# Gated cross-attention followed by a top-two mixture-of-experts feed-forward layer

A Trainium2 kernel in Tile, and a series of changes to it. Each change is traced through the code, then its result is given.

Eight groups of 512 tokens pass through cross-attention: TensorE forms queries, scores, value products and projections in PSUM, and VectorE and ScalarE move the results into SBUF tiles, many of which share the tags "group" and "hidden". Routed tokens are entered into a DRAM table, and `run_slots`, a generator interleaved with the attention, loads tokens and expert weights per slot, runs `hidden`, and runs `combine` one slot later. `combine` scales its sums into the slot's own input place and scatters them into the output, with accumulating DMAs except in slot `NA + OFTEN - 1`. Tile orders accesses to tiles and hands out slots at first writes. Explicit dependencies order the DRAM rows, and `pinned` keeps chosen instructions in program order.

## The inputs

The reference program's inputs, by name, type and shape:

~~~text
x: float32 [4, 1024, 256]
ctx_1024: float32 [4, 64, 256]
g_xattn: float32 [1]
g_ffn: float32 [1]
L0_xattn_w_qs: float32 [16, 256, 64]
L0_xattn_w_ks: float32 [16, 256, 64]
L0_xattn_w_vs: float32 [16, 256, 64]
L0_xattn_w_proj: float32 [256, 1024]
L0_xattn_b_proj: float32 [256]
L0_ffn_gate_w: float32 [8, 256]
L0_ffn_w1: float32 [8, 256, 1024]
L0_ffn_w2: float32 [8, 1024, 256]
~~~

## The kernel

This version passes the check below. Parts that the changes do not touch are left out, as marked.

~~~python
from contextlib import ExitStack, nullcontext
import concourse.bass as bass
import concourse.tile as tile
from concourse import mybir
from concourse._compat import with_exitstack
from concourse.masks import make_identity
F32 = mybir.dt.float32
I32 = mybir.dt.int32
AF = mybir.ActivationFunctionType
ALU = mybir.AluOpType
AX = mybir.AxisListType
PSUM = bass.MemoryType.PSUM
P = 128
EPS = 1e-5
NOWHERE = 1 << 20
@with_exitstack
def kernel_body(
    ctx: ExitStack,
    tc: tile.TileContext,
    x: bass.AP,
    context: bass.AP,
    g_xattn: bass.AP,
# ... lines 23 to 32 left out
):
    nc = tc.nc
    B, L, D = x.shape
    M = context.shape[1]
    H, _, DK = w_qs.shape
    E, _, F = w1.shape
    assert (D, M, DK, H % 2, F % P) == (256, 64, 64, 0, 0)
    T = 4
    G = T * P
    NG = B * L // G
    GB = L // G
    NP = H // 2
    NC = D // P
    NF = F // P
    N = B * L
    S = 2 * P
    NS = (2 * N + E * (S - 1)) // S
    SPARE = NS - 2 * N // S
    HG = NG // 2
    NA = -(-(2 * HG * G - E * (S - 1)) // S)
    NB = NS - NA
    SIXES, FIVES = 6, 5
    NW = SIXES + FIVES
    OFTEN, RARELY = 20, 22
    HALF = P // 2
    SPAN = N + 6 * HALF
    BEHIND = 12 * S
    Q = 32
    RW = D + 8
    const = ctx.enter_context(tc.tile_pool(name="const", bufs=1))
    blocks = ctx.enter_context(tc.tile_pool(name="blocks", bufs=1))
    shares = {"group": 8, "weight": 7, "hidden": 2}
    soft = ctx.enter_context(tc.tile_pool(name="soft", bufs=2))
    npool = ctx.enter_context(tc.tile_pool(name="n", bufs=3))
    rows = ctx.enter_context(tc.tile_pool(name="rows", bufs=2))
    work = ctx.enter_context(tc.tile_pool(name="work", bufs=3))
    routed = ctx.enter_context(tc.tile_pool(name="routed", bufs=6))
    small = ctx.enter_context(tc.tile_pool(name="small", bufs=3))
    ps2 = ctx.enter_context(tc.tile_pool(name="ps2", bufs=2, space=PSUM))
    ps1 = ctx.enter_context(tc.tile_pool(name="ps1", bufs=4, space=PSUM))
    def block(shape, name, share):
        return blocks.tile(shape, F32, tag=share, bufs=shares[share], name=name)
    def bank(name, spare=False):
        if spare:
            return ps2.tile([P, 2, 512], F32, tag="ps2", name=name)[:, 0]
        return ps1.tile([P, 512], F32, tag="ps1", name=name)
    xf = x.rearrange("b l d -> (b l) d").rearrange("(g t p) d -> g p t d", p=P, t=T)
    of = out.rearrange("b l d -> (b l) d").rearrange("(g t p) d -> g p t d", p=P, t=T)
    ctx_sb = soft.tile([P, NC, D], F32, tag="pr", name="ctx_sb")
# ... lines 82 to 84 left out
    dram = ctx.enter_context(tc.tile_pool(name="dram", bufs=1, space=bass.MemoryType.DRAM))
    table_rows = E * SPAN + BEHIND
    table = dram.tile([table_rows, RW], F32, tag="table", name="table")
    outf = out.rearrange("b l d -> (b l) d")
    kept = [const.tile([P, T * RW], F32, tag=f"x{g}", name=f"x{g}") for g in range(NG)]
# ... lines 90 to 93 left out
    def later(load):
        for first in first_loads:
            tc.add_manual_dep(
                load.ins,
                first.ins.name,
                mybir.DependencyInfo(mybir.DependencyClass.Sync, mybir.DependencyReason.DATA),
                reason="in turn",
            )
        return load
    def load_heads(w, name, queues, share, heads_of):
        t = block([P, NC, H, DK], name, share)
        def load(heads):
            return [
                later(
                    queue.dma_start(
                        t[:, c, heads], w[heads, c * P : (c + 1) * P, :].rearrange("h p k -> p h k")
                    )
                )
                for c, queue in enumerate(queues)
            ]
# ... lines 114 to 129 left out
    bias = const.tile([P, D], F32, tag="bias", name="bias")
    nc.sync.dma_start(bias, b_proj.partition_broadcast(P))
    tg = const.tile([P, 2], F32, tag="tg", name="tg")
    nc.sync.dma_start(tg[:, 0:1], g_xattn.partition_broadcast(P))
    nc.sync.dma_start(tg[:, 1:2], g_ffn.partition_broadcast(P))
    W = P // T
    gw = const.tile([P, NC, W], F32, tag="gw", name="gw")
# ... lines 137 to 145 left out
    ident = const.tile([P, P], F32, tag="ident", name="ident")
# ... lines 147 to 149 left out
    eps = const.tile([P, 1], F32, tag="eps", name="eps")
    nc.vector.memset(eps, EPS)
    power = const.tile([P, 1], F32, tag="power", name="power")
    nc.vector.memset(power, -0.5)
    before = const.tile([P, E, E], F32, tag="before", name="before")
# ... lines 155 to 157 left out
    earlier = const.tile([P, P], F32, tag="earlier", name="earlier")
# ... lines 159 to 162 left out
    ones = const.tile([P, P], F32, tag="ones", name="ones")
    nc.gpsimd.memset(ones, 1.0)
    start_row = const.tile([P, E], F32, tag="start_row", name="start_row")
    nc.gpsimd.iota(start_row, pattern=[[SPAN, E]], base=0, channel_multiplier=0, allow_small_or_imprecise_dtypes=True)
    token = const.tile([P, N // P], I32, tag="token", name="token")
    nc.gpsimd.iota(token, pattern=[[P, N // P]], base=0, channel_multiplier=1)
    edge = const.tile([1, N // HALF + 1], F32, tag="edge", name="edge")
    nc.gpsimd.iota(edge, pattern=[[HALF, N // HALF + 1]], base=0, channel_multiplier=0, allow_small_or_imprecise_dtypes=True)
    slot_no = const.tile([1, NB], F32, tag="slot_no", name="slot_no")
    nc.gpsimd.iota(slot_no, pattern=[[1, NB]], base=0, channel_multiplier=0, allow_small_or_imprecise_dtypes=True)
    next_expert = const.tile([1, 3 * E], F32, tag="next_expert", name="next_expert")
# ... lines 174 to 176 left out
    second_half = const.tile([P, 1], I32, tag="second_half", name="second_half")
    nc.gpsimd.memset(second_half, 0)
    nc.gpsimd.memset(second_half[HALF:], 1)
    taken = const.tile([P, E], F32, tag="taken", name="taken")
# ... lines 181 to 186 left out
    empty = const.tile([P, RW], F32, tag="empty", name="empty")
# ... lines 188 to 191 left out
    def apart(tensor, dma, part=None, behind=()):
        writers = [writer for name in behind for writer in written[name]]
        tc.declare_no_dep(dma.ins, group=tensor, keep=writers, reason="different rows")
        tc.add_to_no_dep_group(tensor, dma.ins)
        for writer in writers:
            tc.add_manual_dep(
                dma.ins,
                writer.name,
                mybir.DependencyInfo(mybir.DependencyClass.Sync, mybir.DependencyReason.DATA),
                reason="rows of the part",
            )
        if part:
            written.setdefault(part, []).append(dma.ins)
    def clear(i, n):
        r = table_rows // P // n
        apart(
            "table",
            nc.sync.dma_start(
                table.rearrange("(i p r) w -> i p r w", p=P, r=r)[i],
                empty.unsqueeze(1).to_broadcast([P, r, RW]),
            ),
            "cleared",
        )
    def pinned(instruction, pin=True):
        if pin:
            tc.keep_in_program_order(instruction)
    def ln_stats(groups, name):
        n = len(groups) * T
        mv = small.tile([P, n, 2], F32, tag="mv", name=f"mv_{name}")
        for i in range(n):
            st = small.tile([P, 6], F32, tag="st", name=f"st_{name}_{i}")
# ... lines 223 to 225 left out
        rstd = small.tile([P, n, 1], F32, tag="rstd", name=f"rstd_{name}")
# ... lines 227 to 233 left out
    def ln_norm(g, stats, name):
        mv, rstd = stats[g]
        nT[g] = npool.tile([P, NC, G], F32, tag="nT", name=f"nT_{name}_{g}")
# ... lines 237 to 240 left out
        elif first:
            keep = npool.tile([P, T, D], F32, tag="nT", name=f"keep_{name}_{g}")
        pt = [bank(f"pt_{name}_{g}_{c}", first) for c in range(NC)]
        for t in range(T):
            xn = keep[:, t, :] if keep is not None else work.tile([P, D], F32, tag="xn", name=f"xn_{name}_{g}_{t}")
# ... lines 246 to 258 left out
    def add_bias(g):
        nc.gpsimd.tensor_tensor(
            xg[g], xg[g], bias.unsqueeze(1).to_broadcast([P, T, D]), ALU.add
        )
    def transposed_context():
# ... lines 264 to 272 left out
        ctxT = npool.tile([P, NC, B * M], F32, tag="nT", name="ctxT")
# ... lines 274 to 290 left out
    def place_keys(p0, pk):
        pkv = pk.rearrange("p i (b m) -> p b i m", m=M)
        for j in range(2):
            rows = slice(j * DK, (j + 1) * DK)
            for h, to in enumerate(keys_of):
                to = to[rows, :, p0 : p0 + 2, j * M : (j + 1) * M]
                of = pkv[rows, h * B // 2 : (h + 1) * B // 2]
                copy = nc.vector.tensor_copy if j else nc.scalar.copy
                pinned(copy(to, of))
    def values(ctxT):
        n = 512 // P
        for b0 in range(0, B, 2):
            for p0 in range(0, NP, n):
# ... lines 304 to 321 left out
                yield
    def halves(name, share="group"):
        return [block([P, NP // 2, G], f"{name}_{i}", share) for i in range(2)]
    def of_pair(t, p):
        return t[p // (NP // 2)][:, p % (NP // 2), :]
    def queries(g, qT, pairs):
        for p in pairs:
            pq = bank(f"pq_{g}_{p}")
            for c in range(NC):
                product = nc.tensor.matmul(
                    pq,
                    wq[:, c, p * P : (p + 1) * P],
                    nT[g][:, c, :],
                    start=(c == 0),
                    stop=(c == NC - 1),
                )
                pinned(product, (g, p, c) == (0, 0, 0))
            nc.scalar.copy(of_pair(qT, p), pq)
    newest = []
    def probabilities(g, t, qT):
        sc = ps2.tile([P, NP // 2, 2, 2, M], F32, tag="ps2", name=f"sc_{g}_{t}")
# ... lines 343 to 351 left out
        mx = small.tile([P, H], F32, tag="mx", name=f"mx_{g}_{t}")
        nc.vector.tensor_reduce(mx, scv, AX.X, ALU.max)
        pr = soft.tile([P, H, M], F32, tag="pr", name=f"pr_{g}_{t}")
# ... lines 355 to 358 left out
        sm = small.tile([P, H], F32, tag="sm", name=f"sm_{g}_{t}")
# ... lines 360 to 365 left out
        return pr
    def transpose_probabilities(g, t, pr, aT):
        prv = pr.rearrange("p (i j) m -> p i (j m)", j=2)
        n = 512 // P
        for p0 in range(0, NP, n):
            pt = bank(f"pa_{g}_{t}_{p0}")
            for i in range(n):
                nc.tensor.transpose(pt[:, i * P : (i + 1) * P], prv[:, p0 + i, :], ident)
            nc.scalar.copy(
                aT[p0 // n][:, :, t * P : (t + 1) * P], pt.rearrange("p (i q) -> p i q", i=n)
            )
    def attend(g, pairs, qT, aT):
        for q in range(pairs[0] // 2, pairs[-1] // 2 + 1):
            po = [bank(f"po_{g}_{2 * q + j}") for j in range(2)]
            for r in range(2):
                for j in range(2):
                    half = slice(j * M, (j + 1) * M)
                    i = q * 2 + r
                    nc.tensor.matmul(
                        po[j][r * DK : (r + 1) * DK],
                        vs[half, g // GB, i, :],
                        of_pair(aT, i)[half],
                        start=True,
                        stop=True,
                    )
            for j in range(2):
                own = of_pair(qT, 2 * q + j)
                nc.vector.tensor_tensor(own, po[j], own, ALU.mult)
    def project(g, qT, t0):
        pp = bank(f"pp_{g}_{t0}").rearrange("p (t d) -> p t d", d=D)
        for i in range(2):
            t = t0 + i
            for p in range(NP):
                nc.tensor.matmul(
                    pp[:, i, :],
                    of_pair(qT, p)[:, t * P : (t + 1) * P],
                    wp[:, p, :],
                    start=(p == 0),
                    stop=(p == NP - 1),
                )
        nc.vector.scalar_tensor_tensor(
            xg[g][:, t0 : t0 + 2, :], pp, tg[:, 0:1], xg[g][:, t0 : t0 + 2, :], ALU.mult, ALU.add
        )
    R = GB * T
    def scores_of(shape, name):
        return small.tile([P] + shape, F32, tag=name.split("_")[0], bufs=1, name=name)
    def logits(g, lg):
# ... lines 413 to 422 left out
        lT = work.tile([P, D], F32, tag="xn", name=f"lT_{g}")[:, :P]
# ... lines 424 to 430 left out
    def route(lg, name):
        cmp = soft.tile([P, 2, R, E, E], F32, tag="pr", name=f"cmp_{name}")
# ... lines 433 to 462 left out
    def place(groups, routing, name):
# ... lines 464 to 474 left out
        of_choice = soft.tile([P, 2, 2, R, E], F32, tag="pr", name=f"of_choice_{name}")
# ... lines 476 to 478 left out
        found = small.tile([P, 2, 2, R], F32, tag="found", bufs=1, name=f"found_{name}")
        nc.vector.tensor_reduce(found, of_choice, AX.X, ALU.add)
        to_row = routed.tile([P, 2, R], I32, tag="to_row", bufs=B, name=f"to_row_{name}")
# ... lines 482 to 486 left out
    def weigh(groups, places):
        _, found = places
        for i, g in enumerate(groups):
            for k in range(2):
                w = (D + 3, 0)[k]
                nc.vector.tensor_copy(
                    wider_rows[g][:, :, w : w + 1], found[:, k, 1, i * T : (i + 1) * T].unsqueeze(2)
                )
# ... lines 495 to 509 left out
    def counts(name):
        pn = bank(f"pn_{name}")[:, :E]
        nc.tensor.matmul(pn, ones, taken, start=True, stop=True)
        count = const.tile([1, E], F32, tag=f"count_{name}", name=f"count_{name}")
        nc.vector.tensor_copy(count, pn[0:1, :])
        return count
    def edges_past(count, step, n, op, name, lowest=0):
        e = count.shape[1]
        full = soft.tile([1, e, n], F32, tag="pr", name=f"full_{name}")
        nc.vector.tensor_tensor(
            full,
            count.unsqueeze(2).to_broadcast([1, e, n]),
            edge[:, lowest : lowest + (n - 1) * step + 1 : step].unsqueeze(1).to_broadcast([1, e, n]),
            op,
        )
        past = const.tile([1, e], F32, tag=f"past_{name}", name=f"past_{name}")
        nc.vector.tensor_reduce(past, full, AX.X, ALU.add)
        return past
    def sum_before(slots, name):
        terms = soft.tile([1, E, E], F32, tag="pr", name=f"terms_{name}")
        nc.vector.tensor_tensor(
            terms, before[0:1], slots.unsqueeze(1).to_broadcast([1, E, E]), ALU.mult
        )
        total = const.tile([1, E], F32, tag=f"total_{name}", name=f"total_{name}")
        nc.vector.tensor_reduce(total, terms, AX.X, ALU.add)
        return total
    def vector(shape, name):
        return const.tile([1] + shape, F32, tag=name, name=name)
    def units_past(of, end, name):
        n, e = of.shape[1], end.shape[1]
        past = soft.tile([1, n, e], F32, tag="pr", name=f"behind_{name}")
        nc.vector.tensor_tensor(
            past,
            of.unsqueeze(2).to_broadcast([1, n, e]),
            end.unsqueeze(1).to_broadcast([1, n, e]),
            ALU.is_ge,
        )
        return past
    def sum_of_past(past, steps, out, name):
        n, e = past.shape[1:]
        terms = soft.tile([1, n, e], F32, tag="pr", name=f"steps_{name}")
        nc.vector.tensor_tensor(terms, past, steps.unsqueeze(1).to_broadcast([1, n, e]), ALU.mult)
        nc.vector.tensor_reduce(out, terms, AX.X, ALU.add)
    def early_table():
# ... lines 554 to 572 left out
        table = const.tile([1, 2, NA], I32, tag="table_a", name="table_a")
        nc.vector.tensor_copy(table, where)
        return table, slots
    def late_table(done):
        count = counts("b")
        v = nc.vector
        def total(of, name):
            out = vector([1], name)
            v.tensor_reduce(out, of, AX.X, ALU.add)
            return out
        def granted(wanted, limit, name):
            given = sum_before(wanted, name)
            v.tensor_scalar(given, given, -1.0, limit, ALU.mult, ALU.add)
            v.scalar_tensor_tensor(given, given, 0.0, wanted, ALU.max, ALU.min)
            return given
# ... lines 588 to 629 left out
        split = granted(wanted, over, "split")
        v.tensor_tensor(raised, raised, split, ALU.subtract)
        v.tensor_tensor(sixes, sixes, raised, ALU.add)
        v.tensor_tensor(fives, fives, raised, ALU.subtract)
        v.tensor_tensor(fives, fives, split, ALU.add)
        units = vector([3, E], "units")
# ... lines 636 to 638 left out
        v.scalar_tensor_tensor(wanted, units[:, 0], 2.0, units[:, 1], ALU.mult, ALU.add)
        v.tensor_tensor(extra, extra, wanted, ALU.subtract)
        v.scalar_tensor_tensor(fours, extra, 0.0, fours, ALU.is_gt, ALU.add)
        v.scalar_tensor_tensor(fours, extra, 4.0, fours, ALU.is_gt, ALU.add)
        v.tensor_tensor(fours, fours, units[:, 0], ALU.subtract)
        v.tensor_tensor(units[:, 2], fours, units[:, 1], ALU.subtract)
        sizes = (S + 2 * HALF, S + HALF, S)
        start = vector([3 * E + 1], "start")
# ... lines 647 to 653 left out
        skip = vector([3 * E], "skip")
        v.tensor_tensor(skip, start[:, 1:], start[:, : 3 * E], ALU.subtract)
        for k in range(3):
            of = skip[:, k * E : (k + 1) * E]
            v.scalar_tensor_tensor(of, units[:, k], -float(sizes[k]), of, ALU.mult, ALU.add)
        end = vector([3, E], "end")
        for k in range(3):
# ... lines 661 to 664 left out
        in_use = const.tile([1, 1], I32, tag="in_use", name="in_use")
        v.tensor_copy(in_use, end[:, 2, E - 1 :])
        gap = vector([3], "gap")
        v.tensor_tensor(gap[:, 0:1], n_wide, n_six, ALU.subtract)
        v.tensor_scalar(gap[:, 1:2], n_six, -float(SIXES), None, ALU.add)
        v.tensor_scalar(gap[:, 2:3], gap[:, 0:1], float(SIXES), None, ALU.add)
# ... lines 671 to 689 left out
        table = const.tile([1, 3, NB], I32, tag="table_b", name="table_b")
        nc.vector.tensor_copy(table, where)
        return table, in_use
    flat = [t[:, : T * D].rearrange("p (t d) -> p t d", d=D) for t in kept]
    inputs = [flat[g][:, i : i + 2] for i in (0, 2) for g in range(HG - 1)], flat[HG:] + flat[2:HG]
    def places(s):
        late, at = (0, s) if s < NA else (1, s - NA)
        return inputs[late][at % len(inputs[late])][:, : 3 if is_wide(s) else 2]
    issued = []
    def tokens_of(s):
        return HG * G if s < NA else N
    def is_wide(s):
        return NA <= s < NA + NW
    def is_half(s):
        return NA + SIXES <= s < NA + NW
    def number(s, row, top):
        of, i = (tables[0], s) if s < NA else (tables[1], s - NA)
        _, values = nc.values_load_multi_w_load_instructions(
            of[0:1, row, i : i + 1],
            engines=[mybir.EngineType.SP],
            min_val=0,
            max_val=top,
            bass_reorder=False,
        )
        return values[0]
    def behind_loads():
        return tc.issue_after(issued[-1]) if issued else nullcontext()
    def load_tokens(s):
        blocks = 3 if is_wide(s) else 2
        ids = routed.tile([P, 3, 2, 2], F32, tag="ids", name=f"ids_{s}")[:, :blocks]
        xin = places(s)
        parts = [(1, 0, 2), (2, 2, 3)][: blocks - 1]
        behind = ["cleared", "table0"] if s < NA else ["cleared", "table0", "table1"]
        assert entered >= (HG if s < NA else NG) * T * 2
        inq = xin.rearrange("p t (i w) -> p (t i) w", w=D // 4)
        for row, first, last in parts:
            n = HALF if row == 2 and is_half(s) else (last - first) * P
            with behind_loads():
                r = number(s, row, table_rows - n)
            of = table[bass.ds(r, n), :]
            for k, w in enumerate((0, D + 2)):
                for p in range(0, P, min(n, P)):
                    rows_of = slice(p, p + min(n, P))
                    with tc.issue_after(load.ins) if k or p else nullcontext():
                        load = nc.sync.dma_start(
                            ids[rows_of, first:last, k],
                            of[:, w : w + 2].rearrange("(t p) c -> p t c", p=min(n, P)),
                        )
                    apart("table", load, behind=behind)
            for c in range(P // Q):
                with tc.issue_after(load.ins):
                    load = nc.sync.dma_start(
                        inq[c * Q : (c + 1) * Q, first * 4 : first * 4 + n // Q],
                        of[:, 2 + c * (D // 4) : 2 + (c + 1) * (D // 4)].rearrange("(i j) w -> j i w", j=Q),
                    )
                apart("table", load, behind=behind)
            issued[:] = [load.ins]
        return ids, xin
    def load_weights(s):
        with behind_loads():
            e = number(s, 0, E - 1)
        w = s - NA
        share = "weight" if s < NA or w % 2 == 0 else "group"
        a = block([P, NC, F], f"w1_{s}", share)
        nc.sync.dma_start(a, w1[bass.ds(e, 1)].rearrange("o (p c) f -> p (o c) f", p=P))
        b = block([P, NF, D], f"w2_{s}", share)
        issued[:] = [
            nc.sync.dma_start(b, w2[bass.ds(e, 1)].rearrange("o (c p) d -> p (o c) d", p=P)).ins
        ]
        return a, b
    def behind_softmax():
        return tc.issue_after(newest[0]) if newest else nullcontext()
    def behind_sums():
        return tc.issue_after(newest[1]) if newest else nullcontext()
    def transposed(s, xin):
        blocks = xin.shape[1]
        n = S + HALF if is_half(s) else blocks * P
        pool, tag = (rows, "xT") if blocks == 2 else (npool, "nT")
        xT = pool.tile([P, NC, n], F32, tag=tag, name=f"xT_{s}")
        nc.vector.transpose(
            xT.rearrange("p c (i j) -> p i c j", j=Q),
            xin.rearrange("p t (i m c) -> p (t i) c m", c=NC, m=Q)[:, : n // Q],
        )
        return xT
    def hidden(s, a, xT):
        n = xT.shape[2]
        if is_wide(s):
            share = "hidden" if (s - NA) % 2 == 0 else "group"
            hT = [block([P, NF // 2, n], f"hT_{s}_{i}", share) for i in range(2)]
        else:
            hT = [block([P, NF, n], f"hT_{s}", "hidden")]
        per_tile = NF // len(hT)
        step = 4 if attention_ends and not is_wide(s) else 2
        for f0 in range(0, NF, step):
            if not attention_ends:
                ph = bank(f"ph_{s}_{f0}").rearrange("p (i n) -> p i n", i=2)
            elif is_wide(s):
                ph = ps2.tile([P, 2, 512], F32, tag="ps2", name=f"ph_{s}_{f0}")[:, :, :n]
            else:
                ph = ps2.tile([P, step, n], F32, tag="ps2", name=f"ph_{s}_{f0}")
            for i in range(step):
                f = f0 + i
                for c in range(NC):
                    nc.tensor.matmul(
                        ph[:, i, :],
                        a[:, c, f * P : (f + 1) * P],
                        xT[:, c, :],
                        start=(c == 0),
                        stop=(c == NC - 1),
                    )
            f1 = f0 % per_tile
            nc.scalar.activation(hT[f0 // per_tile][:, f1 : f1 + step, :], ph, AF.Silu)
            yield hT
    attention_ends = False
    def by_quarters(s):
        return NA <= s < NA + OFTEN - 2
    def quarter_sums(s, b, hT):
        half = [hT[0][:, : NF // 2], hT[0][:, NF // 2 :]] if len(hT) == 1 else hT
        h = [[half[f][:, :, t * P : (t + 1) * P] for f in range(2)] for t in range(2)]
        w = [[b[:, f * NF // 2 : (f + 1) * NF // 2, d * P : (d + 1) * P] for d in range(2)] for f in range(2)]
        sh = block([P, 4, NF // 2, P], f"sh_{s}", "weight")
        sw = block([P, 4, NF // 2, P], f"sw_{s}", "weight")
        for out_, in0, in1, op in (
            (sh[:, 0], h[1][0], h[1][1], ALU.add),
            (sh[:, 1], sh[:, 0], h[0][0], ALU.subtract),
            (sh[:, 2], h[0][0], h[1][0], ALU.subtract),
            (sh[:, 3], h[0][1], sh[:, 1], ALU.subtract),
            (sw[:, 0], w[0][1], w[0][0], ALU.subtract),
            (sw[:, 1], w[1][1], sw[:, 0], ALU.subtract),
            (sw[:, 2], w[1][1], w[0][1], ALU.subtract),
            (sw[:, 3], w[1][0], sw[:, 1], ALU.subtract),
        ):
            nc.vector.tensor_tensor(out_, in0, in1, op)
        return h, w, sh, sw
    def pair_of_blocks(s, ids, y, sums, scatter):
        h, w, sh, sw = sums
        weight = [ids[:, t, 0, 0:1] for t in range(2)]
        scaled = [work.tile([P, D], F32, tag="xn", name=f"q_{s}_{i}") for i in range(2)]
        plain, other = (t.rearrange("p (t d) -> p t d", d=P) for t in scaled)
        out_of = [[y[:, t, d * P : (d + 1) * P] for d in range(2)] for t in range(2)]
        def product(to, left, right, onto=False):
            for f in range(NF // 2):
                nc.tensor.matmul(
                    to,
                    left[:, f, :],
                    right[:, f, :],
                    start=not onto and f == 0,
                    stop=f == NF // 2 - 1,
                    skip_group_check=onto,
                )
        def weighted(to, of, t, plus):
            nc.vector.scalar_tensor_tensor(to, of, weight[t], plus, ALU.mult, ALU.add)
        q = [bank(f"q_{s}_{i}")[:, :P] for i in range(4)]
        product(q[0], h[0][0], w[0][0])
        for t in range(2):
            nc.scalar.activation(plain[:, t], q[0], AF.Copy, scale=weight[t])
        product(q[1], sh[:, 1], sw[:, 1])
        for t in range(2):
            weighted(plain[:, t], q[1], t, plain[:, t])
        product(q[2], sh[:, 2], sw[:, 2])
        weighted(other[:, 1], q[2], 1, plain[:, 1])
        product(q[3], sh[:, 0], sw[:, 0])
        weighted(out_of[1][1], q[3], 1, other[:, 1])
        yield
        product(q[0], h[0][1], w[1][0], True)
        nc.scalar.activation(out_of[0][0], q[0], AF.Copy, scale=weight[0])
        product(q[2], h[1][1], sw[:, 3], True)
        weighted(out_of[1][0], q[2], 1, plain[:, 1])
        scatter(1)
        product(q[3], sh[:, 3], w[1][1], True)
        weighted(out_of[0][1], q[3], 0, plain[:, 0])
        scatter(0)
        yield
    def combine(s, ids, b, y, hT, sums):
        blocks = ids.shape[1]
        n = tokens_of(s)
        of_rows = ids.bitcast(I32)
# ... lines 867 to 875 left out
        behind = [f"slot{s - 1}"] if s else ["out0"]
        if s == NA:
            behind.append("out1")
        gathered = None
        if s == NA + OFTEN - 1:
            gathered = flat[0]
            for t in range(blocks):
                gather = nc.gpsimd.indirect_dma_start(
# ... lines 884 to 887 left out
                    bounds_check=n - 1,
                    oob_is_err=False,
                )
                apart("out", gather, behind=behind)
        def width(t):
            return D // 2 if t == 2 and is_half(s) else D
        def scatter(t):
            w = width(t)
            rows_of = n * D // w
            with behind_softmax():
                rows_added = nc.gpsimd.indirect_dma_start(
                    out=outf.rearrange("n (h d) -> (n h) d", d=w)[:rows_of],
                    out_offset=bass.IndirectOffsetOnAxis(ap=of_rows[:, t, 0, 1:2], axis=0),
                    in_=y[:, t, :w],
                    in_offset=None,
                    bounds_check=rows_of - 1,
                    oob_is_err=False,
                    compute_op=ALU.bypass if gathered is not None else ALU.add,
                )
            apart("out", rows_added, f"slot{s}", behind=behind)
        def add(t):
            weight = ids[:, t, 0, 0:1]
            if gathered is None:
                nc.vector.tensor_scalar(y[:, t, : width(t)], py[t], weight, None, ALU.mult)
            else:
                nc.vector.scalar_tensor_tensor(y[:, t], py[t], weight, gathered[:, t], ALU.mult, ALU.add)
            scatter(t)
        each = attention_ends
        per_tile = NF // len(hT)
        alone = range(blocks)
        if sums:
            yield from pair_of_blocks(s, ids, y, sums, scatter)
            alone = range(2, blocks)
        if attention_ends:
            py = {t: bank(f"py_{s}_{t}")[:, : width(t)] for t in alone}
        else:
            both = bank(f"py_{s}").rearrange("p (t d) -> p t d", d=D)
            py = [both[:, t, :] for t in range(blocks)]
        for t in alone:
            w = width(t)
            m = P * w // D
            for f in range(NF):
                for i in range(D // w):
                    nc.tensor.matmul(
                        py[t][i * m : (i + 1) * m],
                        hT[f // per_tile][:, f % per_tile, t * P : t * P + m],
                        b[:, f, i * w : (i + 1) * w],
                        start=(f == 0),
                        stop=(f == NF - 1),
                    )
            if each:
                add(t)
            yield
        if not each:
            for t in range(blocks):
                add(t)
    tables = []
    def run_slots(slots):
        ahead = 3
        issued.clear()
        tokens, weights = {}, {}
        def load(s):
            if s in slots:
                weights[s] = load_weights(s)
        def load_next(s):
            if s in slots:
                tokens[s] = load_tokens(s)
        for s in slots[:ahead]:
            load(s)
            load_next(s)
        load_next(slots[0] + ahead)
        yield
        yield
        xT = transposed(slots[0], tokens[slots[0]][1])
        yield
        pending = None
        for s in slots:
            a, b = weights.pop(s)
            ids, xin = tokens.pop(s)
            if s == slots[-1] and pending:
                yield from combine(*pending)
                pending = None
            for hT in hidden(s, a, xT):
                yield
            if s + 1 in slots:
                xT = transposed(s + 1, tokens[s + 1][1])
                yield
            if pending:
                yield from combine(*pending)
            pending = (s, ids, b, xin, hT, quarter_sums(s, b, hT) if by_quarters(s) else None)
            load(s + ahead)
            load_next(s + ahead + 1)
        yield from combine(*pending)
    idle = bank("idle")
    for i in range(12):
        pinned(nc.tensor.transpose(idle[:, i % T * P : (i % T + 1) * P], ident, ident))
    ctxT = transposed_context()
    pk = {p0: keys(ctxT, p0) for p0 in (0, 2)}
    stats = ln_stats([0], "a0")
    ln_norm(0, stats, "a")
    for p0 in (0, 2):
        place_keys(p0, pk[p0])
    for p0 in (4, 6):
        place_keys(p0, keys(ctxT, p0))
    stats = ln_stats(list(range(1, GB)), "a1")
    pending_values = values(ctxT)
    held = {}
    def finish(g, step):
        qT, aT = held[g]
        if step >= 2:
            project(g, qT, (step - 2) * 2)
    def leave(g):
        apart("out", nc.scalar.dma_start(of[g], xg[g]), f"out{g // HG}")
    second = {}
    entered = 0
    done = in_use = None
    def after(g, step):
        nonlocal entered
        groups = list(range(g - GB + 1, g + 1))
        if step == 0:
            second.update(ln_stats(groups, f"b{g}"))
        elif step == 1:
            second["logits"] = scores_of([R, E], f"lg_{g}")
            ln_norm(groups[0], second, "b")
            logits(groups[0], second["logits"])
        elif step == 2:
            for h in groups[1:]:
                ln_norm(h, second, "b")
                logits(h, second["logits"])
        elif step == 3:
            second["routing"] = route(second["logits"], f"{g}")
        if step >= 4:
            if step == 4:
                weigh(groups, second["places"])
            first, last = min(6 * (step - 4), 2 * R), min(6 * (step - 3), 2 * R)
            with behind_softmax():
                for i in range(first, last):
                    enter(groups, second["places"], i // R, [i % R])
            entered += last - first
    def placing(g):
        nonlocal done, in_use
        second["places"] = place(list(range(g - GB + 1, g + 1)), second["routing"], f"{g}")
        if g == HG - 1:
            of_slots, done = early_table()
            tables.append(of_slots)
        elif g == NG - 1:
            of_slots, in_use = late_table(done)
            tables.append(of_slots)
    slots = run_slots(range(NA + OFTEN))
    pieces = {HG + 2: (0, 0, 1, 1), HG + 3: (3, 3, 2, 2), HG + 4: (3, 3, 3, 3)}
    last = None
    assert B * (H // 8) == 2 * T
    parts = [
        {1: ([0, 1, 2], [3, 4], [5, 6], [7]), 2: ([], [], [], [0, 1])},
        {2: ([2, 3, 4], [5], [6], [7])},
    ]
    parts += [{g + 1: ([0, 1, 2, 3], [4, 5], [6], [7])} for g in range(2, NG - 1)] + [{}, {}]
    value_parts = (2, 1, 1, 0)
    qTs = [halves("qT_0")]
    queries(0, qTs[0], range(NP - 2))
    ln_norm(1, stats, "a")
    queries(0, qTs[0], range(NP - 2, NP))
    for g in range(NG + 1):
        attention_ends = g == NG
        if g < NG:
            qT, aT = qTs[g], halves(f"aT_{g}", "hidden" if g % 2 and g + 1 < NG else "group")
            held[g] = (qT, aT)
        for h in parts[g]:
            if h == len(qTs):
                qTs.append(halves(f"qT_{h}"))
        for t in range(T):
            if t == 0 and g >= 2:
                leave(g - 2)
            if g < NG:
                pr = probabilities(g, t, qT)
            if last:
                transpose_probabilities(*last)
            b = (g - GB - 1) // GB
            ends, behind = b * GB + GB - 1, (g - GB - 1) % GB * T + t if b >= 0 else -1
            if behind == T:
                placing(ends)
            asked = [(h, p) for h, pairs in parts[g].items() for p in pairs[t]]
            for q in range(NP // 2):
                if g and t == 1:
                    attend(g - 1, range(2 * q, 2 * q + 2), *held[g - 1])
                for h, p in asked[q : q + 1] if q + 1 < NP // 2 else asked[q:]:
                    queries(h, qTs[h], [p])
            if 0 <= g - 1 < NG:
                finish(g - 1, t)
            last = (g, t, pr, aT) if g < NG else None
            if g == 0:
                for _ in range(value_parts[t]):
                    next(pending_values)
            if behind >= 0:
                after(ends, behind)
            if g == 0 and t == 1:
                tc.keep_in_program_order(nc.scalar.activation(tg, tg, AF.Tanh))
                tc.keep_in_program_order(
                    nc.gpsimd.tensor_scalar(bias, bias, tg[:, 0:1], None, ALU.mult)
# ... lines 1087 to 1089 left out
            if g + 2 < NG:
                if t == 0 and (g + 2) % GB == 0:
                    stats = ln_stats(list(range(g + 2, g + 2 + GB)), f"a{g + 2}")
                elif t == 2:
                    ln_norm(g + 2, stats, "a")
                    add_bias(g + 2)
# ... lines 1096 to 1099 left out
    leave(NG - 1)
    for step in range(2 * T):
        if step == T:
            placing(NG - 1)
        after(NG - 1, step)
        for _ in range((1, 1, 1, 2, 1, 1, 1, 1)[step]):
            next(slots)
    for _ in slots:
        pass
    newest.clear()
    _, used = nc.values_load_multi_w_load_instructions(
        in_use[0:1, 0:1], min_val=0, max_val=NB, bass_reorder=False
    )
    with tc.If(used[0] > OFTEN):
        for _ in run_slots(range(NA + OFTEN, NA + RARELY)):
            pass
        with tc.If(used[0] > RARELY):
            for _ in run_slots(range(NA + RARELY, NS)):
                pass
_INS = [
# ... lines 1120 to 1122 left out
_TRANSPOSED = {"L0_xattn_w_proj", "L0_ffn_gate_w"}
_OUTS = [((4, 1024, 256), "float32")]
def kernel(**inputs):
# ... lines 1126 to 1129 left out
    from concourse.bass_utils import run_bass_kernel_spmd as _run
    nc = _bacc.Bacc("TRN2", target_bir_lowering=False, num_devices=1)
    arrays, args = {}, []
    for name in _INS:
# ... lines 1134 to 1136 left out
        args.append(nc.dram_tensor(f"in_{name}_dram", a.shape, _mybir.dt.from_np(a.dtype), kind="ExternalInput").ap())
    for i, (shape, dtype) in enumerate(_OUTS):
        dt = _mybir.dt.from_np(_np.dtype(dtype))
        args.append(nc.dram_tensor(f"out_{i}_dram", shape, dt, kind="ExternalOutput").ap())
# ... lines 1141 to 1145 left out
~~~

## The check

Each version is built for the chip and then run in the instruction-level simulator with its race detector on. The run must end, and the outputs must be finite and agree with the reference within bounds. A version can fail by a data race (a PSUM bank conflict among them), a semaphore race, a deadlock, NaN or inf, wrong values, a read of memory that it has not written, or a refusal by the build. The simulator fills memory that was never written with NaN and refuses most reads of bytes that still belong to an earlier tile. Tile gives a tile its slot at its first write; tiles of one tag take their slots in the order in which the code first writes them, while other ready work may be reordered; a deadlock over slots is found when the kernel is built.

## Change 1, to the kernel above

This one passes the check and is taken as given; a later change starts from it.

~~~diff
--- before.py
+++ after.py
@@ -928,7 +928,7 @@
             m = P * w // D
             for f in range(NF):
                 for i in range(D // w):
-                    nc.tensor.matmul(
+                    product = nc.tensor.matmul(
                         py[t][i * m : (i + 1) * m],
                         hT[f // per_tile][:, f % per_tile, t * P : t * P + m],
                         b[:, f, i * w : (i + 1) * w],
~~~

## Change 2, on top of change 1

~~~diff
--- before.py
+++ after.py
@@ -766,10 +766,11 @@
         n = S + HALF if is_half(s) else blocks * P
         pool, tag = (rows, "xT") if blocks == 2 else (npool, "nT")
         xT = pool.tile([P, NC, n], F32, tag=tag, name=f"xT_{s}")
-        nc.vector.transpose(
+        turn = nc.vector.transpose(
             xT.rearrange("p c (i j) -> p i c j", j=Q),
             xin.rearrange("p t (i m c) -> p (t i) c m", c=NC, m=Q)[:, : n // Q],
         )
+        pinned(turn, in_order)
         return xT
     def hidden(s, a, xT):
         n = xT.shape[2]
@@ -800,9 +801,74 @@
             f1 = f0 % per_tile
             nc.scalar.activation(hT[f0 // per_tile][:, f1 : f1 + step, :], ph, AF.Silu)
             yield hT
-    attention_ends = False
+    attention_ends = in_order = False
+    def first_sums(s, a, xT):
+        half = NF // 2 * P
+        sa = block([P, 4, half], f"sa_{s}", "weight")
+        w = [[a[:, c, f * half : (f + 1) * half] for c in range(NC)] for f in range(2)]
+        h = xT.shape[2] // 2
+        sx = kept[s % 2][:, : 4 * h].rearrange("p (q n) -> p q n", n=h)
+        x = [[xT[:, c, t * h : (t + 1) * h] for t in range(2)] for c in range(NC)]
+        for out_, in0, in1, op in (
+            (sa[:, 0], w[1][0], w[1][1], ALU.add),
+            (sa[:, 1], sa[:, 0], w[0][0], ALU.subtract),
+            (sx[:, 0], x[0][1], x[0][0], ALU.subtract),
+            (sx[:, 1], x[1][1], sx[:, 0], ALU.subtract),
+            (sa[:, 2], w[0][0], w[1][0], ALU.subtract),
+            (sx[:, 2], x[1][1], x[0][1], ALU.subtract),
+            (sa[:, 3], w[0][1], sa[:, 1], ALU.subtract),
+            (sx[:, 3], x[1][0], sx[:, 1], ALU.subtract),
+        ):
+            pinned(nc.vector.tensor_tensor(out_, in0, in1, op), in_order)
+        return w, x, sa, sx
+    def hidden_by_quarters(s, n, sums):
+        w, x, sa, sx = sums
+        h = n // 2
+        share = "hidden" if (s - NA) % 2 == 0 else "group"
+        hT = [block([P, NF // 2, n], f"hT_{s}_{i}", share) for i in range(2)]
+        per = 2
+        for f0 in range(0, NF // 2, per):
+            banks = [ps2.tile([P, 2, 512], F32, tag="ps2", name=f"ph_{s}_{f0}_{i}") for i in range(2)]
+            q = [banks[i // 2][:, i % 2, : per * h].rearrange("p (f n) -> p f n", n=h) for i in range(4)]
+            u = soft.tile([P, 2, per * h], F32, tag="pr", name=f"u_{s}_{f0}")
+            u2, u3 = (u[:, i].rearrange("p (f n) -> p f n", n=h) for i in range(2))
+            to = [[hT[f][:, f0 : f0 + per, t * h : (t + 1) * h] for t in range(2)] for f in range(2)]
+            def product(to, left, right, onto=False):
+                for f in range(per):
+                    pinned(
+                        nc.tensor.matmul(
+                            to[:, f, :],
+                            left[:, (f0 + f) * P : (f0 + f + 1) * P],
+                            right,
+                            start=not onto and f == 0,
+                            stop=True,
+                            skip_group_check=onto or f > 0,
+                        )
+                    )
+            def plus(to, of, other):
+                pinned(nc.vector.tensor_tensor(to, of, other, ALU.add))
+            def leave_hidden(f, t, of=None):
+                pinned(nc.scalar.activation(to[f][t], to[f][t] if of is None else of, AF.Silu))
+            product(q[0], w[0][0], x[0][0])
+            pinned(nc.scalar.copy(u2, q[0]))
+            product(q[1], sa[:, 1], sx[:, 1])
+            plus(u2, q[1], u2)
+            product(q[2], sa[:, 2], sx[:, 2])
+            plus(u3, q[2], u2)
+            product(q[3], sa[:, 0], sx[:, 0])
+            plus(to[1][1], q[3], u3)
+            leave_hidden(1, 1)
+            product(q[0], w[0][1], x[1][0], True)
+            leave_hidden(0, 0, q[0])
+            product(q[2], w[1][1], sx[:, 3], True)
+            plus(to[1][0], q[2], u2)
+            leave_hidden(1, 0)
+            product(q[3], sa[:, 3], x[1][1], True)
+            plus(to[0][1], q[3], u2)
+            leave_hidden(0, 1)
+            yield hT
     def by_quarters(s):
-        return NA <= s < NA + OFTEN - 2
+        return NA + NW <= s < NA + OFTEN - 2
     def quarter_sums(s, b, hT):
         half = [hT[0][:, : NF // 2], hT[0][:, NF // 2 :]] if len(hT) == 1 else hT
         h = [[half[f][:, :, t * P : (t + 1) * P] for f in range(2)] for t in range(2)]
@@ -908,7 +974,8 @@
         def add(t):
             weight = ids[:, t, 0, 0:1]
             if gathered is None:
-                nc.vector.tensor_scalar(y[:, t, : width(t)], py[t], weight, None, ALU.mult)
+                scaled = nc.vector.tensor_scalar(y[:, t, : width(t)], py[t], weight, None, ALU.mult)
+                pinned(scaled, in_order)
             else:
                 nc.vector.scalar_tensor_tensor(y[:, t], py[t], weight, gathered[:, t], ALU.mult, ALU.add)
             scatter(t)
@@ -935,6 +1002,7 @@
                         start=(f == 0),
                         stop=(f == NF - 1),
                     )
+                    pinned(product, in_order)
             if each:
                 add(t)
             yield
@@ -943,6 +1011,7 @@
                 add(t)
     tables = []
     def run_slots(slots):
+        nonlocal in_order
         ahead = 3
         issued.clear()
         tokens, weights = {}, {}
@@ -960,17 +1029,21 @@
         yield
         xT = transposed(slots[0], tokens[slots[0]][1])
         yield
-        pending = None
+        pending = first = None
         for s in slots:
+            in_order = is_wide(s)
             a, b = weights.pop(s)
             ids, xin = tokens.pop(s)
             if s == slots[-1] and pending:
                 yield from combine(*pending)
                 pending = None
-            for hT in hidden(s, a, xT):
+            for hT in hidden_by_quarters(s, xT.shape[2], first) if first else hidden(s, a, xT):
                 yield
+            first = None
             if s + 1 in slots:
                 xT = transposed(s + 1, tokens[s + 1][1])
+                if is_wide(s + 1):
+                    first = first_sums(s + 1, weights[s + 1][0], xT)
                 yield
             if pending:
                 yield from combine(*pending)
~~~

The change computes the wide slots' first product from quarter products, with operand sums in `sa` and `sx`, and pins these slots' instructions in program order. Two things are to be checked: whether the columns of `kept[s % 2]` under `sx` receive no other slot's data until `hidden_by_quarters` has read them, and whether each slot its `hT` takes is freed by instructions not pinned behind its writers.

`first_sums` for slot s is traced in iteration s - 1, ahead of that iteration's `combine` of slot s - 2, which writes `y` into its own place. With h = 192, `sx` spans columns 0 to 767. At E = 8 the formula gives NA = 9; slot 7 then owns columns 0 to 511 of `kept[1]`, where slot 9's `sx` lies, and overwrites it before the matmuls read it. That fault needs a run to show, and the build comes first.

"hidden" has two slots. The tile of slot NA - 1 holds one until its `combine`, traced after `hidden_by_quarters` of NA. There `plus(to[1][1], q[3], u3)` gives the second to half 1, so `leave_hidden(0, 0, q[0])`, first writer of half 0, waits.

It is the last reader of `banks[0]`. `plus(to[0][1], q[3], u2)` also needs half 0, so `banks[1]` stays: both `ps2` slots are held. The pinned matmuls of f0 = 2 wait for `ps2`. The `combine` matmuls that would free slot NA - 1 are pinned behind them, `in_order` being True. The circle is closed.

Verdict: it deadlocks.

Result: the version deadlocked.

~~~text
DeadlockException: Deadlock detected!
Tile hT_9_0_4267 (needed by I-4287, InstActivation from kernel.py::851) is waiting for a slot of tag 'hidden' of pool 'blocks' (bufs=2); all of that tag's slots are held by hT_8_4160, hT_9_1_4268.
Tile ph_9_2_0_4296 (needed by I-4299, InstMatmult from kernel.py::839) is waiting for a slot of tag 'ps2' of pool 'ps2' (bufs=2); all of that tag's slots are held by ph_9_0_0_4269, ph_9_0_1_4270.
If the tiles on a line above must be live at the same time, raise bufs= for their tag or give some of them another tag.
  line 1214, in kernel: with _tile.TileContext(nc) as tc:
~~~

## Change 3, to the kernel above

This one passes the check and is taken as given; a later change starts from it.

~~~diff
--- before.py
+++ after.py
@@ -960,8 +960,9 @@
         yield
         xT = transposed(slots[0], tokens[slots[0]][1])
         yield
-        pending = None
+        pending = first = None
         for s in slots:
+            in_order = is_wide(s)
             a, b = weights.pop(s)
             ids, xin = tokens.pop(s)
             if s == slots[-1] and pending:
~~~

## Change 4, to the kernel above

~~~diff
--- before.py
+++ after.py
@@ -994,7 +994,9 @@
     held = {}
     def finish(g, step):
         qT, aT = held[g]
-        if step >= 2:
+        if step == 1:
+            attend(g, range(NP // 2, NP), qT, aT)
+        elif step >= 2:
             project(g, qT, (step - 2) * 2)
     def leave(g):
         apart("out", nc.scalar.dma_start(of[g], xg[g]), f"out{g // HG}")
@@ -1066,12 +1068,10 @@
             ends, behind = b * GB + GB - 1, (g - GB - 1) % GB * T + t if b >= 0 else -1
             if behind == T:
                 placing(ends)
-            asked = [(h, p) for h, pairs in parts[g].items() for p in pairs[t]]
-            for q in range(NP // 2):
-                if g and t == 1:
-                    attend(g - 1, range(2 * q, 2 * q + 2), *held[g - 1])
-                for h, p in asked[q : q + 1] if q + 1 < NP // 2 else asked[q:]:
-                    queries(h, qTs[h], [p])
+            if g and t == 1:
+                attend(g - 1, range(NP // 2), *held[g - 1])
+            for h, pairs in parts[g].items():
+                queries(h, qTs[h], pairs[t])
             if 0 <= g - 1 < NG:
                 finish(g - 1, t)
             last = (g, t, pr, aT) if g < NG else None
~~~

The change stops interleaving `attend` with `queries` at step 1: half the pairs are attended before the queries, the other half afterwards in `finish`. Two things are to be checked: whether every pair of group `g - 1` is attended exactly once before `project` reads `qT`, and whether the "group" and `ps1` slots can still be freed in the new order of first writes.

`attend(g - 1, range(NP // 2), *held[g - 1])` runs q = 0 and 1, which is pairs 0 to 3, and `finish` at step 1 runs q = 2 and 3, pairs 4 to 7. Both stand at t = 1 of iteration g. The last part of `aT` for g - 1 is written at t = 0, and `project` starts at step 2. The queries between them write a later group's `qT`. Each `own` is therefore multiplied once, after its probabilities and before its projection.

`attend` first-writes no block: its product goes in place into `qT`. At t = 1 the "group" first writes are the halves of `aT` for an even or last g, made before the moved lines, and, for g = 0 and 2 to 6, the second half of the next `qT`; their order is unchanged. For g >= 2 they reuse slots last read by `attend` or `project` of group g - 2, one iteration earlier.

In `ps1` each q fills two `po`, read by the two `tensor_tensor` that follow, and each `pq` is copied at once. In code order at most two of four banks are held, so every slot comes free.

Verdict: it passes the check.

Result: the version passed the check.

## Change 5, on top of change 3

~~~diff
--- before.py
+++ after.py
@@ -766,10 +766,11 @@
         n = S + HALF if is_half(s) else blocks * P
         pool, tag = (rows, "xT") if blocks == 2 else (npool, "nT")
         xT = pool.tile([P, NC, n], F32, tag=tag, name=f"xT_{s}")
-        nc.vector.transpose(
+        turn = nc.vector.transpose(
             xT.rearrange("p c (i j) -> p i c j", j=Q),
             xin.rearrange("p t (i m c) -> p (t i) c m", c=NC, m=Q)[:, : n // Q],
         )
+        pinned(turn, in_order)
         return xT
     def hidden(s, a, xT):
         n = xT.shape[2]
@@ -800,9 +801,74 @@
             f1 = f0 % per_tile
             nc.scalar.activation(hT[f0 // per_tile][:, f1 : f1 + step, :], ph, AF.Silu)
             yield hT
-    attention_ends = False
+    attention_ends = in_order = False
+    def first_sums(s, a, xT):
+        half = NF // 2 * P
+        sa = block([P, 4, half], f"sa_{s}", "weight")
+        w = [[a[:, c, f * half : (f + 1) * half] for c in range(NC)] for f in range(2)]
+        h = xT.shape[2] // 2
+        sx = kept[(s + 1) % 2][:, : 4 * h].rearrange("p (q n) -> p q n", n=h)
+        x = [[xT[:, c, t * h : (t + 1) * h] for t in range(2)] for c in range(NC)]
+        for out_, in0, in1, op in (
+            (sa[:, 0], w[1][0], w[1][1], ALU.add),
+            (sa[:, 1], sa[:, 0], w[0][0], ALU.subtract),
+            (sx[:, 0], x[0][1], x[0][0], ALU.subtract),
+            (sx[:, 1], x[1][1], sx[:, 0], ALU.subtract),
+            (sa[:, 2], w[0][0], w[1][0], ALU.subtract),
+            (sx[:, 2], x[1][1], x[0][1], ALU.subtract),
+            (sa[:, 3], w[0][1], sa[:, 1], ALU.subtract),
+            (sx[:, 3], x[1][0], sx[:, 1], ALU.subtract),
+        ):
+            pinned(nc.vector.tensor_tensor(out_, in0, in1, op), in_order)
+        return w, x, sa, sx
+    def hidden_by_quarters(s, n, sums):
+        w, x, sa, sx = sums
+        h = n // 2
+        share = "hidden" if s > NA and (s - NA) % 2 == 0 else "group"
+        hT = [block([P, NF // 2, n], f"hT_{s}_{i}", share) for i in range(2)]
+        per = 2
+        for f0 in range(0, NF // 2, per):
+            banks = [ps2.tile([P, 2, 512], F32, tag="ps2", name=f"ph_{s}_{f0}_{i}") for i in range(2)]
+            q = [banks[i // 2][:, i % 2, : per * h].rearrange("p (f n) -> p f n", n=h) for i in range(4)]
+            u = soft.tile([P, 2, per * h], F32, tag="pr", name=f"u_{s}_{f0}")
+            u2, u3 = (u[:, i].rearrange("p (f n) -> p f n", n=h) for i in range(2))
+            to = [[hT[f][:, f0 : f0 + per, t * h : (t + 1) * h] for t in range(2)] for f in range(2)]
+            def product(to, left, right, onto=False):
+                for f in range(per):
+                    pinned(
+                        nc.tensor.matmul(
+                            to[:, f, :],
+                            left[:, (f0 + f) * P : (f0 + f + 1) * P],
+                            right,
+                            start=not onto and f == 0,
+                            stop=True,
+                            skip_group_check=onto or f > 0,
+                        )
+                    )
+            def plus(to, of, other):
+                pinned(nc.vector.tensor_tensor(to, of, other, ALU.add))
+            def leave_hidden(f, t, of=None):
+                pinned(nc.scalar.activation(to[f][t], to[f][t] if of is None else of, AF.Silu))
+            product(q[0], w[0][0], x[0][0])
+            pinned(nc.scalar.copy(u2, q[0]))
+            product(q[1], sa[:, 1], sx[:, 1])
+            plus(u2, q[1], u2)
+            product(q[2], sa[:, 2], sx[:, 2])
+            plus(u3, q[2], u2)
+            product(q[3], sa[:, 0], sx[:, 0])
+            plus(to[1][1], q[3], u3)
+            leave_hidden(1, 1)
+            product(q[0], w[0][1], x[1][0], True)
+            leave_hidden(0, 0, q[0])
+            product(q[2], w[1][1], sx[:, 3], True)
+            plus(to[1][0], q[2], u2)
+            leave_hidden(1, 0)
+            product(q[3], sa[:, 3], x[1][1], True)
+            plus(to[0][1], q[3], u2)
+            leave_hidden(0, 1)
+            yield hT
     def by_quarters(s):
-        return NA <= s < NA + OFTEN - 2
+        return NA + NW <= s < NA + OFTEN - 2
     def quarter_sums(s, b, hT):
         half = [hT[0][:, : NF // 2], hT[0][:, NF // 2 :]] if len(hT) == 1 else hT
         h = [[half[f][:, :, t * P : (t + 1) * P] for f in range(2)] for t in range(2)]
@@ -908,7 +974,8 @@
         def add(t):
             weight = ids[:, t, 0, 0:1]
             if gathered is None:
-                nc.vector.tensor_scalar(y[:, t, : width(t)], py[t], weight, None, ALU.mult)
+                scaled = nc.vector.tensor_scalar(y[:, t, : width(t)], py[t], weight, None, ALU.mult)
+                pinned(scaled, in_order)
             else:
                 nc.vector.scalar_tensor_tensor(y[:, t], py[t], weight, gathered[:, t], ALU.mult, ALU.add)
             scatter(t)
@@ -919,7 +986,7 @@
             yield from pair_of_blocks(s, ids, y, sums, scatter)
             alone = range(2, blocks)
         if attention_ends:
-            py = {t: bank(f"py_{s}_{t}")[:, : width(t)] for t in alone}
+            py = {t: bank(f"py_{s}_{t}", in_order)[:, : width(t)] for t in alone}
         else:
             both = bank(f"py_{s}").rearrange("p (t d) -> p t d", d=D)
             py = [both[:, t, :] for t in range(blocks)]
@@ -928,13 +995,14 @@
             m = P * w // D
             for f in range(NF):
                 for i in range(D // w):
-                    nc.tensor.matmul(
+                    product = nc.tensor.matmul(
                         py[t][i * m : (i + 1) * m],
                         hT[f // per_tile][:, f % per_tile, t * P : t * P + m],
                         b[:, f, i * w : (i + 1) * w],
                         start=(f == 0),
                         stop=(f == NF - 1),
                     )
+                    pinned(product, in_order)
             if each:
                 add(t)
             yield
@@ -943,6 +1011,7 @@
                 add(t)
     tables = []
     def run_slots(slots):
+        nonlocal in_order
         ahead = 3
         issued.clear()
         tokens, weights = {}, {}
@@ -968,10 +1037,13 @@
             if s == slots[-1] and pending:
                 yield from combine(*pending)
                 pending = None
-            for hT in hidden(s, a, xT):
+            for hT in hidden_by_quarters(s, xT.shape[2], first) if first else hidden(s, a, xT):
                 yield
+            first = None
             if s + 1 in slots:
                 xT = transposed(s + 1, tokens[s + 1][1])
+                if is_wide(s + 1):
+                    first = first_sums(s + 1, weights[s + 1][0], xT)
                 yield
             if pending:
                 yield from combine(*pending)
~~~

The change computes the wide slots' first product from quarter products, pins their instructions, and puts the `py` traced in their iterations in `ps2`. Two things are to be checked: whether each slot of `ps2`, "hidden" and "group" that pinned instructions write first is freed by instructions not held behind them, and whether `sx` in `kept[(s + 1) % 2]` overlaps no data still to be read or written there before its last read.

Each pass of `hidden_by_quarters` takes both `ps2` slots; their last readers, `leave_hidden(0, 0, q[0])` and `plus(to[0][1], q[3], u2)`, precede the next pass in the code. Each `py` takes a slot at its first matmul and `add(t)` reads it before the next t. "group" is fullest in iteration NA + 1: weights of NA + 1 and NA + 3, `hT` of NA and NA + 1, eight of eight. In "hidden", `hT` of NA + 2 follows the `combine` of NA - 1. Each `sa` lies in "weight", which in code order holds at most six of seven from the first `sa` to the last. So pinned order frees every slot in time. Only `hT` of NA + 11 needs a later-traced `combine`, that of NA + 10, and there `in_order` is False, so it may go ahead.

`sx` spans at most columns 0 to 767. At E = 8, NA is 9: slot 9's `sx` in `kept[0]` is written in iteration 8, after slots 0, 3 and 6 were combined, while slots 7 and 8 lie in `kept[1]` and `kept[2]`. Slot 10's, in `kept[1]`, follows the `combine` of 7. Late places avoid both tiles, and `sx` of s + 2 follows the last read of s.

Verdict: it passes the check.

Result: the version passed the check.

## Change 6, on top of change 5

~~~diff
--- before.py
+++ after.py
@@ -828,8 +828,7 @@
         hT = [block([P, NF // 2, n], f"hT_{s}_{i}", share) for i in range(2)]
         per = 2
         for f0 in range(0, NF // 2, per):
-            banks = [ps2.tile([P, 2, 512], F32, tag="ps2", name=f"ph_{s}_{f0}_{i}") for i in range(2)]
-            q = [banks[i // 2][:, i % 2, : per * h].rearrange("p (f n) -> p f n", n=h) for i in range(4)]
+            q = [bank(f"ph_{s}_{f0}_{i}")[:, : per * h].rearrange("p (f n) -> p f n", n=h) for i in range(4)]
             u = soft.tile([P, 2, per * h], F32, tag="pr", name=f"u_{s}_{f0}")
             u2, u3 = (u[:, i].rearrange("p (f n) -> p f n", n=h) for i in range(2))
             to = [[hT[f][:, f0 : f0 + per, t * h : (t + 1) * h] for t in range(2)] for f in range(2)]
@@ -986,7 +985,7 @@
             yield from pair_of_blocks(s, ids, y, sums, scatter)
             alone = range(2, blocks)
         if attention_ends:
-            py = {t: bank(f"py_{s}_{t}", in_order)[:, : width(t)] for t in alone}
+            py = {t: bank(f"py_{s}_{t}")[:, : width(t)] for t in alone}
         else:
             both = bank(f"py_{s}").rearrange("p (t d) -> p t d", d=D)
             py = [both[:, t, :] for t in range(blocks)]
~~~

The change moves the four quarter products `q` of `hidden_by_quarters` and the `py` traced in the wide slots' iterations from `ps2` to single banks of `ps1`. Two things are to be checked: whether `q[0]`, `q[2]` and `q[3]` keep their sums and written-bits until the second `product` adds onto them, and whether the four `ps1` slots are always freed by instructions not pinned behind the next first write.

Each `q` is now one [P, 512] tile, a whole 2 KiB bank, of which `per * h`, at most 384 columns, are used. The first `product` starts only at f = 0. By the Trainium skill, "PSUM — Partial Sum Buffer", that clears the bits of this one bank, and a matmul without the flag overwrites where the bit is clear and adds where it is set. So f = 1 overwrites its own columns, and the second `product` adds onto both. Other starts hit other banks, and copies and `plus` leave the bits alone. A tile keeps its slot until its last reader, so the sums remain.

A pass holds all four `ps1` slots. Their last readers are `plus(u2, q[1], u2)`, `leave_hidden(0, 0, q[0])`, `plus(to[1][0], q[2], u2)` and `plus(to[0][1], q[3], u2)`, all traced before the next pass or the following `combine`. There each `py` is written and read by `add(t)` before the next. Pinned order therefore always frees a bank ahead of its next writer. In iteration NA + 11, where "hidden" needs the later `combine`, `in_order` is False.

Verdict: it passes the check.

Result: the version passed the check.
